# A change to a kernel

A Trainium2 kernel in Tile for eight cores. Each change is traced through the code before it is run; then its result is given, and at the end why.

## The inputs

From the reference program:

~~~python
kernel_name = 'mk_sandwich_d1_jaxref_r8_28a12d'
~~~

The reference program's inputs, by name, type and shape, before any split over the cores:

~~~text
L0_attn_x: bfloat16 [8, 512, 128]
L0_attn_ln_g: bfloat16 [128]
L0_attn_ln_b: bfloat16 [128]
L0_attn_W_in: bfloat16 [128, 512]
L0_attn_conv_w: bfloat16 [256, 1, 4]
L0_attn_conv_b: bfloat16 [256]
L0_attn_W_xp: bfloat16 [256, 40]
L0_attn_W_dt: bfloat16 [8, 256]
L0_attn_dt_bias: bfloat16 [256]
L0_attn_A_log: bfloat16 [256, 16]
L0_attn_D_skip: bfloat16 [256]
L0_attn_W_out: bfloat16 [256, 128]
L0_ffn_W_router: bfloat16 [128, 8]
L0_ffn_b_router: bfloat16 [8]
L0_ffn_W1: bfloat16 [8, 128, 512]
L0_ffn_b1: bfloat16 [8, 512]
L0_ffn_W2: bfloat16 [8, 512, 128]
L0_ffn_b2: bfloat16 [8, 128]
~~~

## The kernel

This version passes the check below. Lines that stand in the diff are not repeated here, as marked.

~~~python
# ... lines 1 to 20 stand in the diff
        tc.sbuf_pool(name="ch", bufs=2) as cp,
# ... lines 22 to 35 stand in the diff
        nc.scalar.dma_start(out=win[:], in_=ins["L0_attn_W_in"][:, :])
        cwr = wp.tile([128, 1024], BF, name="cwr")
        nc.sync.dma_start(
# ... lines 39 to 100 stand in the diff
            S.activation(out_ap, l[:], ACT.Exp, scale=-0.5)
        st = fp.tile([128, NCH, 6], F32, name="st")
# ... lines 103 to 299 stand in the diff
            ri = cp.tile([128, 1], F32, name="ri")
            V.reciprocal(ri[:], sm[:])
# ... lines 302 to 329 stand in the diff
            (recv,) = cc.sems
            cc.remote_dma_broadcast_einops(every[:], mine, remote_sem=recv, repeat="R p f -> S p R f")
            cc.wait_inc(recv, 16, acquire=[every[:]])
        nc.sync.dma_start(
            out=out.rearrange("b (c p) d -> p b c d", p=128),
            in_=every[:].rearrange("p b (c d) -> p b c d", d=128),
        )
~~~

## The check

Each version is built for the chip and then run in the instruction-level simulator with its race detector on. The run must end, and the outputs must be finite and agree with the reference within bounds. A version can fail by a data race, a semaphore race, a deadlock, NaN or inf, wrong values, a read of memory that it has not written, or a refusal by the build. The simulator fills memory that was never written with NaN and refuses most reads of bytes that still belong to an earlier tile. Tile gives a tile its slot at its first write; tiles of one tag take their slots in the order in which the code first writes them, while other ready work may be reordered; a deadlock over slots is found when the kernel is built. The race detector takes semaphore waits and drains, with what follows from them, as order. Queue order serves between TensorE's matmuls and transposes, except in the row-tile case below; on another engine it does not order a compute instruction's write after an earlier compute instruction's read, whatever the distance. It also counts as data races, when nothing orders them, two engines on one PSUM bank and 32-partition quadrant, reads included; two matmuls from different row tiles of one tiling mode into one bank and quadrant; and two Pool instructions in which different Q7 cores both read or both write the same 16 partitions, the cores being counted from each operand's start partition. A wait on an engine's compute instruction covers its earlier compute instructions. Most reads of SBUF or PSUM bytes last written under another tensor's name are refused, padding included.

## Change 1, to the kernel above

~~~diff
--- before.py
+++ after.py
@@ -1,20 +1,22 @@
 import concourse.bass as bass
 from concourse import mybir
-from concourse.kernels.custom_comms.mesh import tile_mesh_allgather_device
 dt = mybir.dt
 F32, F32R, BF, FH = dt.float32, dt.float32r, dt.bfloat16, dt.float16
 ACT = mybir.ActivationFunctionType
 OP = mybir.AluOpType
+ET = mybir.EngineType
 BIG = 1e20
 EPS = 1e-5
 NCH = 4
 T = 128
+LNEXP = "natural_log_exp_and_others"
 def input_shard_spec():
     return {"L0_attn_x": (("core_a", "core_b", "hbm"), None, None)}
 def kernel(tc, ins, outs):
     nc = tc.nc
     out = outs[0]
     x = ins["L0_attn_x"]
+    V, S, G, PE = nc.vector, nc.scalar, nc.gpsimd, nc.tensor
     with (
         tc.sbuf_pool(name="w", bufs=1) as wp,
         tc.sbuf_pool(name="f", bufs=1) as fp,
@@ -22,14 +24,10 @@
         tc.sbuf_pool(name="sc", bufs=3) as sp,
         tc.psum_pool(name="ps", bufs=1) as pp,
         tc.tile_pool(name="dr", bufs=1, space=bass.MemoryType.DRAM) as dp,
+        tc.manual_schedule(engines={ET.PE, ET.Activation, ET.DVE, ET.Pool}),
     ):
-        V, S, G, PE = nc.vector, nc.scalar, nc.gpsimd, nc.tensor
-        def big(name="mm"):
-            return pp.tile([128, 512], F32, name=name, tag="a", bufs=2)
-        def bigB(name="mmb"):
-            return pp.tile([128, 512], F32, name=name, tag="b", bufs=2)
-        def misc(shape, dtype=F32, name="ms"):
-            return pp.tile(shape, dtype, name=name, tag="m", bufs=2)
+        def bank(tag, shape=(128, 512), dtype=F32, bufs=1):
+            return pp.tile(list(shape), dtype, name="ps_" + tag, tag=tag, bufs=bufs)
         x_sb = fp.tile([128, NCH, 128], BF, name="x_sb")
         nc.sync.dma_start(out=x_sb[:], in_=x[0].rearrange("(c p) d -> p c d", p=128))
         win = wp.tile([128, 512], BF, name="win")
@@ -39,62 +37,68 @@
             out=cwr[:],
             in_=ins["L0_attn_conv_w"].rearrange("d o k -> o (d k)").broadcast_to([128, 1024]),
         )
-        rows = wp.tile([8, 128], BF, name="rows")
-        nc.scalar.dma_start(out=rows[0:2, :], in_=ins["L0_attn_conv_b"].rearrange("(h p) -> h p", p=128))
-        nc.scalar.dma_start(out=rows[2:4, :], in_=ins["L0_attn_dt_bias"].rearrange("(h p) -> h p", p=128))
+        rows = wp.tile([6, 128], BF, name="rows")
         nc.scalar.dma_start(out=rows[4:6, :], in_=ins["L0_attn_D_skip"].rearrange("(h p) -> h p", p=128))
-        nc.scalar.dma_start(out=rows[6:7, :], in_=ins["L0_attn_ln_g"].rearrange("(h p) -> h p", p=128))
-        nc.scalar.dma_start(out=rows[7:8, :], in_=ins["L0_attn_ln_b"].rearrange("(h p) -> h p", p=128))
+        nc.sync.dma_start(out=rows[2:3, :], in_=ins["L0_attn_ln_g"].rearrange("(h p) -> h p", p=128))
+        nc.sync.dma_start(out=rows[3:4, :], in_=ins["L0_attn_ln_b"].rearrange("(h p) -> h p", p=128))
+        nc.sync.dma_start(out=rows[0:2, :], in_=ins["L0_attn_conv_b"].rearrange("(h p) -> h p", p=128))
         wxp = wp.tile([128, 2, 40], BF, name="wxp")
         nc.sync.dma_start(out=wxp[:], in_=ins["L0_attn_W_xp"].rearrange("(h p) n -> p h n", p=128))
         wdt = wp.tile([8, 256], BF, name="wdt")
         nc.sync.dma_start(out=wdt[:], in_=ins["L0_attn_W_dt"][:, :])
+        dtrow = wp.tile([1, 256], BF, name="dtrow")
+        nc.sync.dma_start(out=dtrow[:], in_=ins["L0_attn_dt_bias"].rearrange("(o d) -> o d", o=1))
         alog = wp.tile([128, 2, 16], BF, name="alog")
         nc.sync.dma_start(out=alog[:], in_=ins["L0_attn_A_log"].rearrange("(h p) n -> p h n", p=128))
         wout = wp.tile([128, 2, 128], BF, name="wout")
-        nc.sync.dma_start(out=wout[:], in_=ins["L0_attn_W_out"].rearrange("(h p) n -> p h n", p=128))
+        nc.scalar.dma_start(out=wout[:], in_=ins["L0_attn_W_out"].rearrange("(h p) n -> p h n", p=128))
         w1 = wp.tile([128, 8, 512], BF, name="w1")
-        nc.sync.dma_start(out=w1[:], in_=ins["L0_ffn_W1"].rearrange("e i f -> i e f"))
         w1l = wp.tile([128, 8, 512], BF, name="w1l")
-        nc.sync.dma_start(
-            out=w1l[:],
-            in_=ins["L0_ffn_W1"][:, 127:128, :].rearrange("e i f -> i e f").broadcast_to([128, 8, 512]),
-        )
+        wr = wp.tile([128, 8], BF, name="wr")
+        wrl = wp.tile([128, 8], BF, name="wrl")
+        brt = wp.tile([1, 8], BF, name="brt")
         w2 = wp.tile([128, 32, 128], BF, name="w2")
-        nc.sync.dma_start(out=w2[:], in_=ins["L0_ffn_W2"].rearrange("e (f p) d -> p (e f) d", p=128))
         b2 = wp.tile([1, 1024], BF, name="b2")
-        nc.sync.dma_start(out=b2[:], in_=ins["L0_ffn_b2"].rearrange("(o e) d -> o (e d)", o=1))
-        wr = wp.tile([128, 8], BF, name="wr")
-        nc.sync.dma_start(out=wr[:], in_=ins["L0_ffn_W_router"][:, :])
-        wrl = wp.tile([128, 8], BF, name="wrl")
-        nc.sync.dma_start(out=wrl[:], in_=ins["L0_ffn_W_router"][127:128, :].broadcast_to([128, 8]))
-        brt = wp.tile([1, 8], BF, name="brt")
-        nc.sync.dma_start(out=brt[:], in_=ins["L0_ffn_b_router"].rearrange("(o e) -> o e", o=1))
-        dtrow = wp.tile([1, 256], BF, name="dtrow")
-        nc.scalar.dma_start(out=dtrow[:], in_=ins["L0_attn_dt_bias"].rearrange("(o d) -> o d", o=1))
+        def load_ffn():
+            nc.sync.dma_start(out=w1[:], in_=ins["L0_ffn_W1"].rearrange("e i f -> i e f"))
+            nc.sync.dma_start(
+                out=w1l[:],
+                in_=ins["L0_ffn_W1"][:, 127:128, :].rearrange("e i f -> i e f").broadcast_to([128, 8, 512]),
+            )
+            nc.sync.dma_start(out=wr[:], in_=ins["L0_ffn_W_router"][:, :])
+            nc.sync.dma_start(out=wrl[:], in_=ins["L0_ffn_W_router"][127:128, :].broadcast_to([128, 8]))
+            nc.sync.dma_start(out=brt[:], in_=ins["L0_ffn_b_router"].rearrange("(o e) -> o e", o=1))
+            nc.sync.dma_start(out=w2[:], in_=ins["L0_ffn_W2"].rearrange("e (f p) d -> p (e f) d", p=128))
+            nc.sync.dma_start(out=b2[:], in_=ins["L0_ffn_b2"].rearrange("(o e) d -> o (e d)", o=1))
         def sel(out_ap, in_ap, n):
             G.affine_select(
                 out=out_ap, in_=in_ap,
                 pattern=[[0, n], [-1, 128]] if n > 1 else [[-1, 128]],
                 compare_op=OP.is_equal, fill=0.0, base=0, channel_multiplier=1,
             )
+        wz0 = wp.tile([128, 512], BF, name="wz0")
+        V.memset(wz0[:], 0.0)
+        xnT = fp.tile([128, 3 + 512], F32R, name="xnT")
+        V.memset(xnT[:, 0:3].bitcast(F32), 0.0)
+        wxr = wp.tile([128, 2, 128], F32R, name="wxr")
+        V.memset(wxr[:].bitcast(F32), 0.0)
+        epsc = wp.tile([128, 2], F32, name="epsc")
+        V.memset(epsc[:, 0:1], EPS)
+        V.memset(epsc[:, 1:2], EPS * EPS)
+        onesr = wp.tile([1, 128], F32R, name="onesr")
+        V.memset(onesr[:].bitcast(F32), 1.0)
+        onesb = wp.tile([1, 128], BF, name="onesb")
+        V.memset(onesb[:], 1.0)
         onesf = wp.tile([128, 128], F32, name="onesf")
         G.memset(onesf[:], 1.0)
         ident = wp.tile([128, 128], F32, name="ident")
         sel(ident[:], onesf[:], 1)
         identb = wp.tile([128, 128], BF, name="identb")
         G.tensor_copy(identb[:], ident[:])
-        id16 = wp.tile([128, 128], FH, name="id16")
-        G.tensor_scalar(id16[:], ident[:], 16.0, None, op0=OP.mult)
-        onesb = wp.tile([1, 128], BF, name="onesb")
-        G.memset(onesb[:], 1.0)
-        onesr = wp.tile([1, 512], F32R, name="onesr")
-        G.memset(onesr[:].bitcast(F32), 1.0)
-        dtr = wp.tile([1, 256], F32R, name="dtr")
-        G.tensor_copy(dtr[:], dtrow[:])
-        epsc = wp.tile([128, 2], F32, name="epsc")
-        G.memset(epsc[:, 0:1], EPS)
-        G.memset(epsc[:, 1:2], EPS * EPS)
+        pw = bank("h")
+        for i in range(9):
+            PE.matmul(pw[:], lhsT=wz0[:, 0:128], rhs=wz0[:], start=True, stop=True)
+        S.preload_act_table_set(LNEXP)
         def rstd(out_ap, var_ap, w, scale=1.0, b=0):
             l = cp.tile([128, w], F32, name="lnv", tag=f"lnv{w}")
             S.activation(l[:], var_ap, ACT.Ln, bias=epsc[:, b:b + 1], scale=scale)
@@ -103,197 +107,264 @@
         mv = fp.tile([128, NCH, 2], F32, name="mv")
         for c in range(NCH):
             V.bn_stats(st[:, c, :], x_sb[:, c, :])
+        for c in range(NCH):
             V.bn_aggr(mv[:, c, :], st[:, c, :])
         rr = fp.tile([128, NCH], F32, name="rr")
         r1 = fp.tile([128, NCH], F32, name="r1")
         rstd(rr[:], mv[:, :, 1], NCH, scale=1.0 + EPS, b=1)
-        rstd(r1[:], mv[:, :, 1], NCH)
-        xh = fp.tile([128, NCH, 128], F32, name="xh")
-        psx = big("psx")
-        for c in range(NCH):
-            V.tensor_scalar(xh[:, c, :], x_sb[:, c, :], mv[:, c, 0:1], rr[:, c:c + 1], op0=OP.subtract, op1=OP.mult)
-            PE.transpose(psx[:, c * 128:(c + 1) * 128], xh[:, c, :], ident[:])
-        xn0 = fp.tile([128, NCH, 128], BF, name="xn0")
-        for c in range(NCH):
-            G.tensor_scalar(xn0[:, c, :], x_sb[:, c, :], mv[:, c, 0:1], r1[:, c:c + 1], op0=OP.subtract, op1=OP.mult)
-        psv = misc([128, 8], BF, "psv")
-        PE.transpose(psv[:], rows[:], identb[0:8, 0:8])
-        vec = wp.tile([128, 8], F32, name="vec")
-        V.tensor_copy(vec[:], psv[:])
-        convb, dtb, dsk, lng, lnb = vec[:, 0:2], vec[:, 2:4], vec[:, 4:6], vec[:, 6:7], vec[:, 7:8]
         wf = wp.tile([128, 4, 256], F32R, name="wf")
         cwv = cwr[:].rearrange("p (d k) -> p k d", k=4)
         for k in range(4):
             G.tensor_tensor(wf[:, k, :], win[:, 0:256], cwv[:, k, :], op=OP.mult)
         wz = wp.tile([128, 256], F32R, name="wz")
-        G.tensor_copy(wz[:], win[:, 256:512])
-        wxr = wp.tile([128, 2, 128], F32R, name="wxr")
-        G.memset(wxr[:].bitcast(F32), 0.0)
-        G.tensor_copy(wxr[:, :, 0:16], wxp[:, :, 24:40])
-        G.tensor_copy(wxr[:, :, 16:32], wxp[:, :, 8:24])
-        wo = wp.tile([128, 2, 128], F32R, name="wo")
-        G.tensor_copy(wo[:], wout[:])
+        V.tensor_copy(wz[:], win[:, 256:512])
+        xh = fp.tile([128, NCH, 128], F32, name="xh")
+        psx = bank("a", bufs=2)
+        for c in range(NCH):
+            V.tensor_scalar(xh[:, c, :], x_sb[:, c, :], mv[:, c, 0:1], rr[:, c:c + 1], op0=OP.subtract, op1=OP.mult)
+        psv = bank("m", [128, 6], BF)
+        PE.transpose(psv[:], rows[:], identb[0:6, 0:6])
+        vec = wp.tile([128, 6], F32, name="vec")
+        V.tensor_copy(vec[:], psv[:])
+        convb, lng, lnb, dsk = vec[:, 0:2], vec[:, 2:3], vec[:, 3:4], vec[:, 4:6]
+        for c in range(NCH):
+            PE.transpose(psx[:, c * 128:(c + 1) * 128], xh[:, c, :], ident[:])
+        V.tensor_scalar(xnT[:, 3:515], psx[:], lng, lnb, op0=OP.mult, op1=OP.add)
+        rstd(r1[:], mv[:, :, 1], NCH)
+        ea = wp.tile([128, 2, 16], F32, name="ea")
+        S.activation(ea[:], alog[:], ACT.Exp)
+        S.preload_act_table_set("silu_and_others")
+        sz = fp.tile([128, 2, 512], F32, name="sz")
+        xc = fp.tile([128, 2, 512], F32R, name="xc")
+        for h in range(2):
+            ps = bank("b", bufs=2)
+            PE.matmul(ps[:], lhsT=wz[:, h * 128:(h + 1) * 128], rhs=xnT[:, 3:515], start=True, stop=True)
+            S.activation(sz[:, h, :], ps[:], ACT.Silu)
+            ps = bank("a", bufs=2)
+            for k in range(4):
+                PE.matmul(ps[:], lhsT=wf[:, k, h * 128:(h + 1) * 128], rhs=xnT[:, k:k + 512], start=(k == 0), stop=(k == 3))
+            S.activation(xc[:, h, :], ps[:], ACT.Silu, bias=convb[:, h:h + 1])
         wxt = wp.tile([8, 256], BF, name="wxt")
-        pst = misc([8, 256], BF, "pst")
+        pst = bank("m", [8, 256], BF)
         for h in range(2):
             PE.transpose(pst[:, h * 128:(h + 1) * 128], wxp[:, h, 0:8], identb[:])
         V.tensor_copy(wxt[:], pst[:])
         wc = wp.tile([128, 2, 256], F32R, name="wc")
-        psc = big("psc")
+        psc = bank("y")
         for h in range(2):
             PE.matmul(psc[:, h * 256:(h + 1) * 256], lhsT=wxt[:, h * 128:(h + 1) * 128], rhs=wdt[:], start=True, stop=True)
         V.tensor_copy(wc[:].rearrange("p h d -> p (h d)"), psc[:])
-        ea = wp.tile([128, 2, 16], F32, name="ea")
-        S.activation(ea[:], alog[:], ACT.Exp)
+        dtr = wp.tile([1, 256], F32R, name="dtr")
+        V.tensor_copy(dtr[:], dtrow[:])
+        V.tensor_copy(wxr[:, :, 0:16], wxp[:, :, 24:40])
+        V.tensor_copy(wxr[:, :, 16:32], wxp[:, :, 8:24])
+        S.preload_act_table_set(LNEXP)
+        id16 = wp.tile([128, 128], FH, name="id16")
+        G.tensor_scalar(id16[:], ident[:], 16.0, None, op0=OP.mult)
         dA = wp.tile([128, 2, 16, 128], BF, name="dA")
-        for h in range(2):
-            sel(dA[:, h], ea[:, h, :].unsqueeze(2).broadcast_to([128, 16, 128]), 16)
+        def dA_piece(h, g):
+            sel(dA[:, h, g * 4:g * 4 + 4], ea[:, h, g * 4:g * 4 + 4].unsqueeze(2).broadcast_to([128, 4, 128]), 4)
+        dA_piece(0, 0)
+        dA_piece(0, 1)
         dD = wp.tile([128, 2, 128], F32R, name="dD")
-        for h in range(2):
-            sel(dD[:, h, :], dsk[:, h:h + 1].broadcast_to([128, 128]), 1)
-        xnT = fp.tile([128, 3 + 512], F32R, name="xnT")
-        G.memset(xnT[:, 0:3].bitcast(F32), 0.0)
-        V.tensor_scalar(xnT[:, 3:515], psx[:], lng, lnb, op0=OP.mult, op1=OP.add)
-        xc = fp.tile([128, 2, 512], F32R, name="xc")
-        for h in range(2):
-            ps = big("pscv")
-            for k in range(4):
-                PE.matmul(ps[:], lhsT=wf[:, k, h * 128:(h + 1) * 128], rhs=xnT[:, k:k + 512], start=(k == 0), stop=(k == 3))
-            S.activation(xc[:, h, :], ps[:], ACT.Silu, bias=convb[:, h:h + 1])
-        sz = fp.tile([128, 2, 512], F32, name="sz")
-        for h in range(2):
-            ps = bigB("psz")
-            PE.matmul(ps[:], lhsT=wz[:, h * 128:(h + 1) * 128], rhs=xnT[:, 3:515], start=True, stop=True)
-            S.activation(sz[:, h, :], ps[:], ACT.Silu)
+        wo = wp.tile([128, 2, 128], F32R, name="wo")
         delta = fp.tile([128, 2, 512], F32, name="delta")
         du = fp.tile([128, 2, 512], F32, name="du")
         dbf = fp.tile([128, 2, 512], BF, name="dbf")
-        for h in range(2):
-            ps = big("psd")
-            for k in range(2):
-                PE.matmul(ps[:], lhsT=wc[:, k, h * 128:(h + 1) * 128], rhs=xc[:, k, :], start=(k == 0), stop=False)
-            PE.matmul(ps[:], lhsT=dtr[0:1, h * 128:(h + 1) * 128], rhs=onesr[:], start=False, stop=True)
-            m = sp.tile([128, 512], F32, name="spm")
+        a0 = fp.tile([128, NCH, 2, 16], F32, name="a0")
+        duT = [None] * NCH
+        pst8 = {}
+        def tsl(c):
+            return slice(c * T, (c + 1) * T)
+        def pre_a(c, tag):
+            ps = bank(tag, [128, 2, T])
+            for h in range(2):
+                for k in range(2):
+                    PE.matmul(ps[:, h, :], lhsT=wc[:, k, h * 128:(h + 1) * 128], rhs=xc[:, k, tsl(c)], start=(k == 0), stop=False)
+                PE.matmul(ps[:, h, :], lhsT=dtr[0:1, h * 128:(h + 1) * 128], rhs=onesr[:], start=False, stop=True)
+            m = cp.tile([128, 2, T], F32, name="spm")
             S.activation(m[:], ps[:], ACT.Abs)
-            e = sp.tile([128, 512], F32, name="spe")
+            e = cp.tile([128, 2, T], F32, name="spe")
             S.activation(e[:], m[:], ACT.Exp, scale=-1.0)
-            l = sp.tile([128, 512], F32, name="spl")
+            l = cp.tile([128, 2, T], F32, name="spl")
             S.activation(l[:], e[:], ACT.Ln, bias=1.0)
-            w = sp.tile([128, 512], F32, name="spw")
-            V.tensor_scalar(w[:], e[:], 1.0, -1.0, op0=OP.add, op1=OP.add)
-            V.tensor_tensor(w[:], e[:], w[:], op=OP.subtract)
-            V.tensor_tensor(l[:], l[:], w[:], op=OP.add)
-            V.scalar_tensor_tensor(delta[:, h, :], ps[:], 0.0, l[:], op0=OP.max, op1=OP.add)
-            V.tensor_tensor(du[:, h, :], delta[:, h, :], xc[:, h, :].bitcast(F32), op=OP.mult)
-            V.tensor_copy(dbf[:, h, :], delta[:, h, :])
-        psC = bigB("psC")
+            pst8[c] = (ps, e, l)
+        def pre_b(c):
+            ps, e, l = pst8[c]
+            lo = cp.tile([128, 2, T], F32, name="splo")
+            V.tensor_scalar(lo[:], e[:], -0.5, 1.0, op0=OP.mult, op1=OP.add)
+            V.tensor_tensor(lo[:], lo[:], e[:], op=OP.mult)
+            V.tensor_tensor(l[:], l[:], e[:], op=OP.min)
+            V.tensor_tensor(l[:], l[:], lo[:], op=OP.max)
+            V.scalar_tensor_tensor(delta[:, :, tsl(c)], ps[:], 0.0, l[:], op0=OP.max, op1=OP.add)
+        def pre_c(c):
+            S.activation(dbf[:, :, tsl(c)], delta[:, :, tsl(c)], ACT.Copy)
+            V.tensor_tensor(du[:, :, tsl(c)], delta[:, :, tsl(c)], xc[:, :, tsl(c)].bitcast(F32), op=OP.mult)
+            if c > 0:
+                V.tensor_tensor(
+                    a0[:, c], ea[:], delta[:, :, c * T:c * T + 1].broadcast_to([128, 2, 16]), op=OP.mult)
+                S.activation(a0[:, c], a0[:, c], ACT.Exp, scale=-1.0)
+            V.memset(dbf[:, :, c * T:c * T + 1], BIG)
+        def pre_d(c, tag):
+            ps = bank(tag, [128, 2, 128])
+            for h in range(2):
+                PE.transpose(ps[:, h, :], du[:, h, tsl(c)], ident[:])
+            t = fp.tile([128, 2, 128], F32R, name=f"duT{c}")
+            S.activation(t[:], ps[:], ACT.Copy)
+            duT[c] = t
+        pre_a(0, "h")
+        psC = bank("b", bufs=2)
         for k in range(2):
             PE.matmul(psC[:], lhsT=wxr[:, k, :], rhs=xc[:, k, :], start=(k == 0), stop=(k == 1))
         ct = fp.tile([16, 512], FH, name="ct")
         S.activation(ct[:], psC[0:16, :], ACT.Copy, scale=1.0 / 16)
         cd = dp.tile([NCH, 16, T], FH, name="cd")
         nc.sync.dma_start(out=cd[:].rearrange("c n t -> n c t"), in_=ct[:].rearrange("n (c t) -> n c t", c=NCH))
-        psBT = misc([128, NCH, 16], F32, "psBT")
+        psBT = bank("e", [128, NCH, 16])
         for c in range(NCH):
             for k in range(2):
-                PE.matmul(psBT[:, c, :], lhsT=xc[:, k, c * T:(c + 1) * T], rhs=wxr[:, k, 16:32], start=(k == 0), stop=(k == 1))
+                PE.matmul(psBT[:, c, :], lhsT=xc[:, k, tsl(c)], rhs=wxr[:, k, 16:32], start=(k == 0), stop=(k == 1))
         bT = fp.tile([128, NCH, 16], F32, name="bT")
         V.tensor_copy(bT[:], psBT[:])
-        a0a = fp.tile([128, 2, NCH - 1, 16], F32, name="a0a")
-        for h in range(2):
-            for c in range(1, NCH):
-                G.tensor_scalar(a0a[:, h, c - 1, :], ea[:, h, :], delta[:, h, c * T:c * T + 1], None, op0=OP.mult)
-        a0 = fp.tile([128, 2, NCH - 1, 16], F32, name="a0")
-        S.activation(a0[:], a0a[:], ACT.Exp, scale=-1.0)
-        G.memset(dbf[:].rearrange("p h (c t) -> p h c t", t=T)[:, :, :, 0:1], BIG)
-        for e in range(8):
-            G.tensor_tensor(w1[:, e, :], w1[:, e, :], w1l[:, e, :], op=OP.subtract)
-        nc.sync.dma_start(out=w1[127:128, :, :], in_=ins["L0_ffn_b1"].rearrange("(o e) f -> o e f", o=1))
-        wrf = wp.tile([128, 8], F32, name="wrf")
-        V.tensor_tensor(wrf[:], wr[:], wrl[:], op=OP.subtract)
-        brf = wp.tile([1, 8], F32, name="brf")
-        V.tensor_copy(brf[:], brt[:])
-        nc.sync.dma_start(out=wrf[127:128, :], in_=brf[:])
-        outb = fp.tile([128, NCH, 128], BF, name="outb")
-        hprev = None
-        for c in range(NCH):
-            ts_ = slice(c * T, (c + 1) * T)
-            crep = cp.tile([128, 16, T], FH, name="crep")
+        dBt = {}
+        def dB_piece(c, g):
+            if g == 0:
+                dBt[c] = cp.tile([128, 16, 128], F32R, name="dB")
+            sel(dBt[c][:, g * 4:g * 4 + 4], bT[:, c, g * 4:g * 4 + 4].unsqueeze(2).broadcast_to([128, 4, 128]), 4)
+        dB_piece(0, 0)
+        dB_piece(0, 1)
+        crep = {}
+        def load_c(c):
+            crep[c] = cp.tile([128, 16, T], FH, name="crep")
             nc.sync.dma_start(
-                out=crep[:].rearrange("p n t -> p (n t)"),
+                out=crep[c][:].rearrange("p n t -> p (n t)"),
                 in_=cd[c:c + 1].rearrange("c n t -> c (n t)").broadcast_to([128, 16 * T]),
             )
-            psT = misc([128, 2, 128], F32, "psT")
+        load_c(0)
+        load_ffn()
+        load_c(1)
+        pre_b(0)
+        pre_c(0)
+        pre_d(0, "m")
+        wrf = wp.tile([128, 8], F32, name="wrf")
+        brf = wp.tile([1, 8], F32, name="brf")
+        xn0 = fp.tile([128, NCH, 128], BF, name="xn0")
+        outb = fp.tile([128, NCH, 128], BF, name="outb")
+        def w1_piece(e):
+            V.tensor_tensor(w1[:, e, :], w1[:, e, :], w1l[:, e, :], op=OP.subtract)
+            if e == 7:
+                nc.sync.dma_start(out=w1[127:128, :, :], in_=ins["L0_ffn_b1"].rearrange("(o e) f -> o e f", o=1))
+        def wr_prep():
+            V.tensor_tensor(wrf[:], wr[:], wrl[:], op=OP.subtract)
+            V.tensor_copy(brf[:], brt[:])
+            nc.sync.dma_start(out=wrf[127:128, :], in_=brf[:])
+        def xn0_piece(c):
+            G.tensor_scalar(xn0[:, c, :], x_sb[:, c, :], mv[:, c, 0:1], r1[:, c:c + 1], op0=OP.subtract, op1=OP.mult)
+        NS = NCH * 8
+        A, B_, H, Q, CAR, PY = {}, {}, {}, {}, {}, {}
+        def sg(s):
+            c, j = divmod(s, 8)
+            return c, j // 4, j % 4
+        def mm_a(s):
+            c, h, g = sg(s)
+            ps = bank("a", bufs=2)
+            for j in range(4):
+                PE.matmul(ps[:, j * T:(j + 1) * T], lhsT=dA[:, h, g * 4 + j, :], rhs=dbf[:, h, tsl(c)], start=True, stop=True)
+            A[s] = ps
+        def exp_a(s):
+            a = sp.tile([128, 512], F32, name="a")
+            S.activation(a[:], A[s][:], ACT.Exp, scale=-1.0)
+            A[s] = a
+        def mm_b(s):
+            c, h, g = sg(s)
+            ps = bank("b", bufs=2)
+            PE.matmul(ps[:], lhsT=duT[c][:, h, :], rhs=dBt[c][:, g * 4:g * 4 + 4, :].rearrange("p n t -> p (n t)"), start=True, stop=(c == 0))
+            if c > 0:
+                PE.matmul(ps[:].rearrange("p (n t) -> p n t", t=T)[:, :, 0], lhsT=identb[:], rhs=CAR[c - 1][:, h, g * 4:g * 4 + 4], start=False, stop=True)
+            B_[s] = ps
+        def scan(s):
+            c, h, g = sg(s)
+            if g == 0:
+                H[(c, h)] = sp.tile([128, 4, 512], F32, name="hs")
+            V.tensor_tensor_scan(H[(c, h)][:, g, :], A[s][:], B_[s][:], 0.0, op0=OP.mult, op1=OP.add)
+            if g == 3 and c + 1 < NCH:
+                if h == 0:
+                    CAR[c] = cp.tile([128, 2, 16], BF, name="carry")
+                V.tensor_tensor(
+                    CAR[c][:, h, :],
+                    H[(c, h)][:].rearrange("p g (n t) -> p (g n) t", t=T)[:, :, T - 1],
+                    a0[:, c + 1, h, :], op=OP.mult)
+        def qmul(s):
+            c, h, g = sg(s)
+            q = sp.tile([128, 4, T], FH, name="q")
+            G.tensor_tensor(q[:].rearrange("p n t -> p (n t)"), H[(c, h)][:, g, :], crep[c][:, g * 4:g * 4 + 4, :].rearrange("p n t -> p (n t)"), op=OP.mult)
+            Q[s] = q
+        def ysum(s):
+            c, h, g = sg(s)
+            if h == 0 and g == 0:
+                PY[c] = bank("y", [128, 2, T])
+            for j in range(4):
+                PE.matmul(PY[c][:, h, :], lhsT=id16[:], rhs=Q[s][:, j, :], start=(g == 0 and j == 0), stop=False)
+            if g == 3:
+                PE.matmul(PY[c][:, h, :], lhsT=dD[:, h, :], rhs=xc[:, h, tsl(c)], start=False, stop=True)
+        P = [dict() for _ in range(NCH)]
+        def stats(src):
+            s6 = cp.tile([128, 6], F32, name="s6")
+            V.bn_stats(s6[:], src)
+            s2 = cp.tile([128, 2], F32, name="s2")
+            V.bn_aggr(s2[:], s6[:])
+            r = cp.tile([128, 1], F32, name="r")
+            rstd(r[:], s2[:, 1:2], 1)
+            return s2, r
+        def p_yz(c):
+            yz = cp.tile([128, 2, T], F32R, name="yz")
+            V.tensor_tensor(yz[:], PY[c][:], sz[:, :, tsl(c)], op=OP.mult)
+            P[c]["yz"] = yz
+        def p_out(c):
+            ps = bank("m", [128, 128])
             for h in range(2):
-                PE.transpose(psT[:, h, :], du[:, h, ts_], ident[:])
-            duT = cp.tile([128, 2, 128], F32R, name="duT")
-            V.tensor_copy(duT[:], psT[:])
-            dB = cp.tile([128, 16, 128], F32R, name="dB")
-            sel(dB[:], bT[:, c, :].unsqueeze(2).broadcast_to([128, 16, 128]), 16)
-            if c > 0:
-                carry = cp.tile([128, 2, 16], BF, name="carry")
-                G.tensor_tensor(carry[:], a0[:, :, c - 1, :], hprev[:], op=OP.mult)
-            hlast = cp.tile([128, 2, 16], F32, name="hlast")
-            psY = misc([128, 2, 128], F32, "psY")
-            for h in range(2):
-                for g in range(4):
-                    psA = big("psA")
-                    for j in range(4):
-                        PE.matmul(psA[:, j * T:(j + 1) * T], lhsT=dA[:, h, g * 4 + j, :], rhs=dbf[:, h, ts_], start=True, stop=True)
-                    a = sp.tile([128, 512], F32, name="a")
-                    S.activation(a[:], psA[:], ACT.Exp, scale=-1.0)
-                    psB = bigB("psB")
-                    PE.matmul(psB[:], lhsT=duT[:, h, :], rhs=dB[:, g * 4:g * 4 + 4, :].rearrange("p n t -> p (n t)"), start=True, stop=(c == 0))
-                    if c > 0:
-                        PE.matmul(psB[:].rearrange("p (n t) -> p n t", t=T)[:, :, 0], lhsT=identb[:], rhs=carry[:, h, g * 4:g * 4 + 4], start=False, stop=True)
-                    hs = sp.tile([128, 512], F32, name="hs")
-                    V.tensor_tensor_scan(hs[:], a[:], psB[:], 0.0, op0=OP.mult, op1=OP.add)
-                    q = sp.tile([128, 4, T], FH, name="q")
-                    G.tensor_tensor(q[:].rearrange("p n t -> p (n t)"), hs[:], crep[:, g * 4:g * 4 + 4, :].rearrange("p n t -> p (n t)"), op=OP.mult)
-                    if c + 1 < NCH:
-                        G.tensor_copy(hlast[:, h, g * 4:g * 4 + 4], hs[:].rearrange("p (n t) -> p n t", t=T)[:, :, T - 1])
-                    for j in range(4):
-                        PE.matmul(psY[:, h, :], lhsT=id16[:], rhs=q[:, j, :], start=(g == 0 and j == 0), stop=False)
-                PE.matmul(psY[:, h, :], lhsT=dD[:, h, :], rhs=xc[:, h, ts_], start=False, stop=True)
-            hprev = hlast
-            yz = cp.tile([128, 2, T], F32R, name="yz")
-            V.tensor_tensor(yz[:], psY[:], sz[:, :, ts_], op=OP.mult)
-            psO = misc([128, 128], F32, "psO")
-            for h in range(2):
-                PE.matmul(psO[:], lhsT=yz[:, h, :], rhs=wo[:, h, :], start=(h == 0), stop=False)
-            PE.matmul(psO[:], lhsT=identb[:], rhs=xn0[:, c, :], start=False, stop=True)
-            def stats(src, name):
-                s6 = cp.tile([128, 6], F32, name="s6")
-                V.bn_stats(s6[:], src)
-                s2 = cp.tile([128, 2], F32, name="s2")
-                V.bn_aggr(s2[:], s6[:])
-                r = cp.tile([128, 1], F32, name="r")
-                rstd(r[:], s2[:, 1:2], 1)
-                return s2, r
-            s2, r = stats(psO[:], "l3")
-            x1 = cp.tile([128, 128], F32, name="x1")
-            V.tensor_scalar(x1[:], psO[:], s2[:, 0:1], r[:], op0=OP.subtract, op1=OP.mult)
+                PE.matmul(ps[:], lhsT=P[c]["yz"][:, h, :], rhs=wo[:, h, :], start=(h == 0), stop=False)
+            PE.matmul(ps[:], lhsT=identb[:], rhs=xn0[:, c, :], start=False, stop=True)
+            P[c]["o"] = ps
+        def p_ln3(c):
+            P[c]["s3"] = stats(P[c]["o"][:])
+        def p_x1(c):
+            s2, r = P[c]["s3"]
+            x1 = sp.tile([128, 128], F32, name="x1")
+            V.tensor_scalar(x1[:], P[c]["o"][:], s2[:, 0:1], r[:], op0=OP.subtract, op1=OP.mult)
             V.tensor_tensor(x1[:], x1[:], x_sb[:, c, :], op=OP.add)
-            s2, r = stats(x1[:], "l4")
+            P[c]["x1"] = x1
+            P[c]["s4"] = stats(x1[:])
+        def p_xf(c):
+            s2, r = P[c]["s4"]
             xf = cp.tile([128, 128], F32, name="xf")
-            G.memset(xf[:, 127:128], 1.0)
-            V.tensor_scalar(xf[:, 0:127], x1[:, 0:127], s2[:, 0:1], r[:], op0=OP.subtract, op1=OP.mult)
-            psF = misc([128, 128], F32, "psF")
-            PE.transpose(psF[:], xf[:], ident[:])
+            V.memset(xf[:, 127:128], 1.0)
+            V.tensor_scalar(xf[:, 0:127], P[c]["x1"][:, 0:127], s2[:, 0:1], r[:], op0=OP.subtract, op1=OP.mult)
+            P[c]["xf"] = xf
+        def p_xt(c):
+            ps = bank("m", [128, 128])
+            PE.transpose(ps[:], P[c]["xf"][:], ident[:])
+            xfb = cp.tile([128, 128], BF, name="xfb")
+            S.activation(xfb[:], ps[:], ACT.Copy)
             xfT = cp.tile([128, 128], F32, name="xfT")
-            V.tensor_copy(xfT[:], psF[:])
-            xfb = cp.tile([128, 128], BF, name="xfb")
-            V.tensor_copy(xfb[:], psF[:])
-            psL = misc([128, 8], F32, "psL")
-            PE.matmul(psL[:], lhsT=xfT[:], rhs=wrf[:], start=True, stop=True)
+            V.tensor_copy(xfT[:], ps[:])
+            P[c]["xfb"], P[c]["xfT"] = xfb, xfT
+        def p_lg(c):
+            ps = bank("m", [128, 8])
+            PE.matmul(ps[:], lhsT=P[c]["xfT"][:], rhs=wrf[:], start=True, stop=True)
+            P[c]["lgp"] = ps
+        def p_r1(c):
             lg = cp.tile([128, 8], F32, name="lg")
-            V.tensor_copy(lg[:], psL[:])
+            V.tensor_copy(lg[:], P[c]["lgp"][:])
             m8 = cp.tile([128, 8], F32, name="m8")
             V.max(m8[:], lg[:])
             nm = cp.tile([128, 1], F32, name="nm")
             V.tensor_scalar(nm[:], m8[:, 0:1], -1.0, None, op0=OP.mult)
             el = cp.tile([128, 8], F32, name="el")
             S.activation(el[:], lg[:], ACT.Exp, bias=nm[:])
+            P[c]["r"] = (lg, m8, el)
+        def p_r2(c):
+            lg, m8, el = P[c]["r"]
             em = cp.tile([128, 8], F32, name="em")
             sm = cp.tile([128, 1], F32, name="sm")
             V.scalar_tensor_tensor(em[:], lg[:], m8[:, 1:2], el[:], op0=OP.is_ge, op1=OP.mult, accum_out=sm[:])
@@ -302,28 +373,121 @@
             wt = cp.tile([128, 8], F32, name="wt")
             V.tensor_scalar(wt[:], em[:], ri[:], None, op0=OP.mult)
             dW = cp.tile([128, 8, 128], BF, name="dW")
-            sel(dW[:], wt[:].unsqueeze(2).broadcast_to([128, 8, 128]), 8)
-            ye = cp.tile([128, 8, 128], BF, name="ye")
-            for eh in range(2):
-                psE = pp.tile([128, 4, 128], F32, name="psE", tag="e")
-                PE.matmul(psE[:].rearrange("p e d -> p (e d)"), lhsT=onesb[:], rhs=b2[:, eh * 512:(eh + 1) * 512], start=True, stop=False)
-                for e4 in range(4):
-                    e = eh * 4 + e4
-                    psH = pp.tile([128, 4, 128], F32, name="psH", tag="h")
-                    for f in range(4):
-                        PE.matmul(psH[:, f, :], lhsT=w1[:, e, f * 128:(f + 1) * 128], rhs=xfb[:], start=True, stop=True)
-                    hr = sp.tile([128, 4, 128], BF, name="hr")
-                    S.activation(hr[:], psH[:], ACT.Relu)
-                    for f in range(4):
-                        PE.matmul(psE[:, e4, :], lhsT=hr[:, f, :], rhs=w2[:, e * 4 + f, :], start=False, stop=(f == 3 and e4 == 3))
-                S.activation(ye[:, eh * 4:eh * 4 + 4, :], psE[:], ACT.Copy)
-            psM = misc([128, 128], F32, "psM")
+            P[c]["wt"], P[c]["dW"] = wt, dW
+        def p_dw(c, g):
+            sel(P[c]["dW"][:, g * 4:g * 4 + 4], P[c]["wt"][:, g * 4:g * 4 + 4].unsqueeze(2).broadcast_to([128, 4, 128]), 4)
+        def p_l1(c, e, tag="h", eng="S"):
+            ps = bank(tag, [128, 4, 128], bufs=2 if tag in "ab" else 1)
+            for f in range(4):
+                PE.matmul(ps[:, f, :], lhsT=w1[:, e, f * 128:(f + 1) * 128], rhs=P[c]["xfb"][:], start=True, stop=True)
+            hr = sp.tile([128, 4, 128], BF, name="hr")
+            if eng == "S":
+                S.activation(hr[:], ps[:], ACT.Relu)
+            else:
+                V.tensor_scalar(hr[:], ps[:], 0.0, None, op0=OP.max)
+            P[c]["hr", e] = hr
+        def p_l2(c, e):
+            eh, e4 = divmod(e, 4)
+            if e4 == 0:
+                ps = bank("e", [128, 4, 128])
+                P[c]["E", eh] = ps
+                PE.matmul(ps[:].rearrange("p e d -> p (e d)"), lhsT=onesb[:], rhs=b2[:, eh * 512:(eh + 1) * 512], start=True, stop=False)
+            ps = P[c]["E", eh]
+            for f in range(4):
+                PE.matmul(ps[:, e4, :], lhsT=P[c]["hr", e][:, f, :], rhs=w2[:, e * 4 + f, :], start=False, stop=(f == 3 and e4 == 3))
+        def p_ye(c, eh):
+            if eh == 0:
+                P[c]["ye"] = cp.tile([128, 8, 128], BF, name="ye")
+            S.activation(P[c]["ye"][:, eh * 4:eh * 4 + 4, :], P[c]["E", eh][:], ACT.Copy)
+        def p_cmb(c):
+            ps = bank("m", [128, 128])
             for e in range(8):
-                PE.matmul(psM[:], lhsT=dW[:, e, :], rhs=ye[:, e, :], start=(e == 0), stop=(e == 7))
-            s2, r = stats(psM[:], "l5")
+                PE.matmul(ps[:], lhsT=P[c]["dW"][:, e, :], rhs=P[c]["ye"][:, e, :], start=(e == 0), stop=(e == 7))
+            P[c]["M"] = ps
+            P[c]["s5"] = stats(ps[:])
+        def p_fin(c):
+            s2, r = P[c]["s5"]
             of = cp.tile([128, 128], F32, name="of")
-            V.tensor_scalar(of[:], psM[:], s2[:, 0:1], r[:], op0=OP.subtract, op1=OP.mult)
-            V.tensor_tensor(outb[:, c, :], of[:], x1[:], op=OP.add)
+            V.tensor_scalar(of[:], P[c]["M"][:], s2[:, 0:1], r[:], op0=OP.subtract, op1=OP.mult)
+            V.tensor_tensor(outb[:, c, :], of[:], P[c]["x1"][:], op=OP.add)
+        prog = {}
+        def at(s, fn, *a):
+            prog.setdefault(s, []).append((fn, a))
+        for i, (h, g) in enumerate([(0, 2), (0, 3), (1, 0), (1, 1), (1, 2), (1, 3)]):
+            at(i, dA_piece, h, g)
+        at(0, dB_piece, 0, 2)
+        at(1, dB_piece, 0, 3)
+        for c, s0, tg in ((1, 0, "h"), (2, 2, "e"), (3, 4, "h")):
+            at(s0, pre_a, c, tg)
+            at(s0 + 1, pre_b, c)
+            at(s0 + 2, pre_c, c)
+            at(s0 + 3, pre_d, c, "m")
+        for c in range(1, NCH):
+            for g in range(4):
+                at(8 * (c - 1) + 4 + g, dB_piece, c, g)
+            if c >= 2:
+                at(8 * (c - 1) + 2, load_c, c)
+        for h in range(2):
+            at(5, lambda h=h: sel(dD[:, h, :], dsk[:, h:h + 1].broadcast_to([128, 128]), 1))
+        at(5, lambda: S.activation(wo[:], wout[:], ACT.Copy))
+        for c in range(NCH):
+            at(6 + c, xn0_piece, c)
+        for e in range(8):
+            at(4 + e, w1_piece, e)
+        at(12, wr_prep)
+        for c in range(NCH):
+            sl = 8 * c + 7
+            at(sl + 2, p_yz, c)
+            at(sl + 3, p_out, c)
+            at(sl + 3, p_ln3, c)
+            at(sl + 4, p_x1, c)
+            at(sl + 5, p_xf, c)
+            at(sl + 6, p_xt, c)
+            at(sl + 7, p_lg, c)
+            last = c == NCH - 1
+            if not last:
+                for e in range(8):
+                    at(sl + 7 + e, p_l1, c, e)
+                    at(sl + 8 + e, p_l2, c, e)
+                    if e % 4 == 3:
+                        at(sl + 8 + e, p_ye, c, e // 4)
+                at(sl + 7, p_r1, c)
+                at(sl + 8, p_r2, c)
+                at(sl + 9, p_dw, c, 0)
+                at(sl + 10, p_dw, c, 1)
+                at(sl + 16, p_cmb, c)
+                at(sl + 17, p_fin, c)
+            else:
+                tags = ["h", "a", "b", "a", "b", "h", "a", "b"]
+                for e in range(8):
+                    at(sl + 7 + e, p_l1, c, e, tags[e], "S" if e % 2 == 0 else "V")
+                    at(sl + 9 + e, p_l2, c, e)
+                    if e % 4 == 3:
+                        at(sl + 9 + e, p_ye, c, e // 4)
+                at(sl + 7, p_r1, c)
+                at(sl + 8, p_r2, c)
+                at(sl + 9, p_dw, c, 0)
+                at(sl + 9, p_dw, c, 1)
+                at(sl + 17, p_cmb, c)
+                at(sl + 17, p_fin, c)
+        mm_a(0)
+        exp_a(0)
+        mm_b(0)
+        mm_a(1)
+        for s in range(0, max(max(prog), NS + 2) + 1):
+            if s + 1 < NS:
+                mm_b(s + 1)
+            if s + 2 < NS:
+                mm_a(s + 2)
+            if s + 1 < NS:
+                exp_a(s + 1)
+            if 0 <= s - 2 < NS:
+                ysum(s - 2)
+            if s < NS:
+                scan(s)
+                qmul(s)
+            for fn, a in prog.get(s, []):
+                fn(*a)
         every = fp.tile([128, 8, NCH * 128], BF, name="every")
         mine = outb[:].rearrange("p c d -> p (c d)")
         with tc.collective(replica_groups=[list(range(8))], shared_outs=[every[:]], sems=1) as cc:
~~~

### Trace

1. The hunks, in the diff's order.
- Header: the mesh import goes; `ET` and `LNEXP` are added.
- Contexts: `tc.manual_schedule(engines={ET.PE, ET.Activation, ET.DVE, ET.Pool})` is added. `big`, `bigB` and `misc` become `bank`, with PSUM tags a and b (two slots each) and h, m, e, y (one each).
- Loads: `rows` shrinks to [6,128], several loads change queue, and the FFN loads move into `load_ffn`.
- Constants: memsets move to VectorE, nine warm-up matmuls use tag h, and table preloads are added.
- Prologue: reordered. `dA` is built in pieces by `dA_piece`; `dD` and `wo` are only declared there.
- Chunk preparation: split into `pre_a` to `pre_d`, with `dB_piece` and `load_c`.
- Main loop: a software pipeline of `mm_a`, `exp_a`, `mm_b`, `scan`, `qmul`, `ysum`, plus a table `prog` filled by `at`.
- Tail: p_ functions placed at step numbers in `prog`.

2. PSUM count: a 2, b 2, h, m, e, y make 8 banks. Each full tile is 512 fp32, one 2 KiB bank. The eight banks of the Trainium skill's page "PSUM — Partial Sum Buffer" are filled exactly, and no more is asked.

3. Does tag y deadlock in program order? `psc` is copied to `wc` before the loop. `PY[0]` is first written by `ysum(0)` at s=2. Its last matmul is `ysum(7)` at s=9, and `p_yz` reads it at sl+2=9, after that call. `PY[1]` opens at s=10. The spacing holds for every chunk.

4. Does tag m deadlock? `pre_d` uses it at 3, 5 and 7, each emptied at once. Then `p_out(0)` comes at 10 with its last read in `p_x1` at 11, `p_xt` at 13, `p_lg` at 14 with `p_r1` in the same step but later in the list, `p_out(1)` at 18, `p_xt(1)` at 21, `p_lg(1)` at 22, `p_cmb(0)` at 23 and `p_fin(0)` at 24. `p_out(2)` is at 26. Each user ends before the next begins.

5. Tags h and e. `pre_a(1)` takes h at 0 and `pre_b(1)` frees it at 1; `pre_a(3)` takes it at 4 and is freed at 5; `p_l1` starts at 14. Tag e is held by `psBT`, then by `pre_a(2)` over 2 to 3, then by `p_l2` from 15. `p_ye(0,1)` at 22 precedes `p_l2(1,0)` at 23. No cycle.

6. Tags a and b. At step s, `mm_a(s+2)` is issued while A[s+1] awaits `exp_a(s+1)`: two live. `mm_b(s+1)` is issued while B[s] awaits `scan(s)`: two live. Both fit. The last chunk's `p_l1` uses a and b from step 39, and `mm_a(31)` was issued at 29.

7. SBUF rings. `hr` in the last chunk: at sl+9, `p_l2(3,0)` enters the list before `p_l1(3,2)`, so at most three are live, with three slots. `x1` lives from sl+4 to sl+17 with starts 8 apart, so two are live in three slots. `carry`, `dB` and `crep` have two slots; `crep[2]` loads at 10, after `qmul(7)` at 7. These fit.

8. Does `mm_b` read `CAR` and `dBt` after their writes? `mm_b(8)` runs at s=7 before `scan(7)`, but it reads `CAR[0][:, 0, 0:4]`, written in `scan(3)`. `mm_b(12)` at s=11 reads half 1, written in `scan(7)`. `dB_piece(0,2)` is in prog 0 and its reader `mm_b(2)` is issued at s=1; piece 3 is in prog 1 and its reader comes at s=2. The leads hold.

9. The same question for `dA`. Before the loop, only `dA_piece(0, 0)` and `dA_piece(0, 1)` run, which fill `dA[:, 0, 0:8]`. The others come from `for i, (h, g) in enumerate([(0, 2), (0, 3), (1, 0), (1, 1), (1, 2), (1, 3)])` with `at(i, dA_piece, h, g)`: (0,2) at step 0, (0,3) at 1, up to (1,3) at 5.

10. The readers: `mm_a(0)` and `mm_a(1)` run before the loop and use g=0 and 1. At s=0 the body issues `mm_b(1)`, then `mm_a(s + 2)` = `mm_a(2)`, then `exp_a(1)`, `scan(0)` and `qmul(0)`. Only after these does `for fn, a in prog.get(s, [])` run. `sg(2)` gives c=0, h=0, g=2, so `lhsT=dA[:, h, g * 4 + j, :]` covers `dA[:, 0, 8:12]`. The Pool select that writes those bytes comes later in the same trip.

11. Could a dependency still put the write first? Accesses are tracked in the order traced. The matmul is the earlier access, so the later select waits for it as a write after a read. No prior write covers `dA[:, 0, 8:12]`: `dA` is one allocation in `wp` with one slot, and nothing memsets it. The matmul therefore reads never-written bytes, whatever the Pool's speed.

12. It recurs: `mm_a(3)` at s=1 precedes `dA_piece(0,3)`, and `mm_a(4)` at s=2 precedes `dA_piece(1,0)`, through `mm_a(7)` at s=5 before `dA_piece(1,3)`. From chunk 1 on (`mm_a(8)` at s=6) every piece exists.

13. `dD` has the same shape. `at(5, lambda h=h: sel(dD[:, h, :], ...))` runs after `ysum(3)` at s=5. With g=3, that call issues `lhsT=dD[:, h, :]` for h=0 before any write of `dD`, so this tile has no first write behind it at all. `wo` at 5 is first read by `p_out` at 10, and `xn0` at 6 to 9 likewise; both hold.

14. Remaining places. `w1_piece` at 4 to 11 and `wr_prep` at 12 precede `p_l1` at 14 and `p_lg` at 14. The four DMAs into `rows` cover all six partitions before `psv`. SBUF growth is small against the usable space: `hs` takes 24 KiB over three slots and `dB` 16 KiB over two. `V.memset` writes SBUF targets, and no Pool operand is in PSUM.

15. Weighing: slot order, banks and the carry lead all close. The certain fault is the one-trip lag in steps 9 to 13: `mm_a(2)` takes weights from unwritten `dA`, and `ysum(3)` takes them from unwritten `dD`. NaN would follow through `exp_a(2)`, but the first event is the unwritten read itself. The forecast is a failure as a read of memory never written, with NaN as the nearest alternative label.

Verdict before the run: it reads memory that it has not written, or goes out of bounds (chance of passing: 3 in 100).

### Result

The version read memory that it had not written, or went out of bounds.

~~~text
concourse.bass_interp.WorkerFailure: Worker process crashed during simulation: 1 (exit code 1), 2 (exit code 1), 3 (exit code 1), 4 (exit code 1), 5 (exit code 1), 6 (exit code 1), 7 (exit code 1), 8 (exit code 1)
Worker 1 raised RuntimeError: Attempt to read data for sbuf tensor dA_251 (id: 48) accessed memory that's uninitialized
(The other workers' errors are in this exception's `raised`, and on stderr.)
~~~

## Trying a fix

Steps 9 to 12 found this fault: dA_251 in the message is the tile `dA`, and Worker 1's "uninitialized" read fits `mm_a(2)`. Every later `dA` piece must move one trip earlier, the first before the loop. Step 13's `dD` slip, hidden behind it, needs step 4.

~~~diff
--- before.py
+++ after.py
@@ -167,4 +167,5 @@
         dA_piece(0, 0)
         dA_piece(0, 1)
+        dA_piece(0, 2)
         dD = wp.tile([128, 2, 128], F32R, name="dD")
         wo = wp.tile([128, 2, 128], F32R, name="wo")
@@ -414,5 +415,5 @@
         def at(s, fn, *a):
             prog.setdefault(s, []).append((fn, a))
-        for i, (h, g) in enumerate([(0, 2), (0, 3), (1, 0), (1, 1), (1, 2), (1, 3)]):
+        for i, (h, g) in enumerate([(0, 3), (1, 0), (1, 1), (1, 2), (1, 3)]):
             at(i, dA_piece, h, g)
         at(0, dB_piece, 0, 2)
@@ -429,5 +430,5 @@
                 at(8 * (c - 1) + 2, load_c, c)
         for h in range(2):
-            at(5, lambda h=h: sel(dD[:, h, :], dsk[:, h:h + 1].broadcast_to([128, 128]), 1))
+            at(4, lambda h=h: sel(dD[:, h, :], dsk[:, h:h + 1].broadcast_to([128, 128]), 1))
         at(5, lambda: S.activation(wo[:], wout[:], ACT.Copy))
         for c in range(NCH):
~~~

Piece (0,2) now precedes `mm_a(2)`, and pieces (0,3) to (1,3) at steps 0 to 4 precede `mm_a(3)` to `mm_a(7)` at steps 1 to 5. `dD` at step 4 precedes `ysum(3)` at step 5. No tile or slot is added, and the moved selects need only `ea`, `dsk` and `onesf`-free inputs written in the prologue. The remaining risk is a race or wrong values later in the pipeline that the early stop hid; the counted lifetimes make a pass likely. Chance of passing: 77 in 100.

The patched version passed the check.

The run confirms that no unwritten read and no fault hidden behind the first is left in the simulator; the patched version was not run on a chip. The patch cures the fault and keeps the pipeline: one `dA` select moves ahead of the loop, and the other five `dA` pieces of the table and both `dD` selects move one step earlier. No run tested the `dD` hunk alone. "needs step 4" holds for h = 0 only: h = 1 is first read by `ysum(7)` at step 9, so step 5 served it.

## Why change 1 failed

The deciding rule is that Tile takes dependencies in traced order: a read traced before the write makes the write wait, and the read finds nothing. The order is in the code, and the unwritten read is in the message. Before the change, both selects of `dA` and both of `dD` stood in full ahead of the chunk loop, so no reader could be traced first. A chip would be harmed: the matmul would use whatever SBUF held as weights.

The trace in hindsight. The forecast was right. Steps 9 to 11 decided it, by comparing the prologue's two pieces with `mm_a(2)` in trip 0 and noting that the select is traced later. Step 12's list recounts correctly. Step 13's second fault is real in the code for h = 0, but the run stopped at `dA`, so it never showed in a run, and the patched version no longer has it. The passing result closes the slot doubts of steps 3 to 7 for that version. No step rested on left-out lines.

To carry over. When a straight-line kernel becomes a software pipeline with a step table, compare for each part of a tile written by the table the step of its write with the step of its earliest read, lookahead or not, minding whether the table runs before or after that read within a trip.
